# A change to a kernel

A Trainium2 kernel in raw Bass. Each change is traced through the code before it is run; then its result is given, and at the end why.

## The inputs

From the reference program:

~~~python
kernel_name = 'mk_sandwich_d4_jaxref_r8_ea86f2'
~~~

The reference program's inputs, by name, type and shape:

~~~text
L0_attn_x: float32 [8, 512, 128]
L0_attn_wq_w: float32 [128, 128]
L0_attn_wq_b: float32 [128]
L0_attn_wk_w: float32 [128, 128]
L0_attn_wk_b: float32 [128]
L0_attn_wv_w: float32 [128, 128]
L0_attn_wv_b: float32 [128]
L0_attn_wo_w: float32 [128, 128]
L0_attn_wo_b: float32 [128]
L0_attn_qn_w: float32 [8]
L0_attn_kn_w: float32 [8]
L0_ffn_w1_w: float32 [512, 128]
L0_ffn_w1_s: float32 [512]
L0_ffn_w2_w: float32 [512, 128]
L0_ffn_w2_s: float32 [512]
L0_ffn_h1_w: float32 [512, 512]
L0_ffn_h1_s: float32 [512]
L0_ffn_h2_w: float32 [512, 512]
L0_ffn_h2_s: float32 [512]
L0_ffn_w3_w: float32 [128, 512]
L0_ffn_w3_s: float32 [128]
L1_attn_W_qkv: float32 [384, 128]
L1_attn_b_qkv: float32 [384]
L1_ffn_norm_scale: float32 [128]
L1_ffn_gate_w: float32 [32, 128]
L1_ffn_gate_b: float32 [32]
L1_ffn_w1: float32 [32, 256, 128]
L1_ffn_b1: float32 [32, 256]
L1_ffn_w2: float32 [32, 128, 128]
L1_ffn_b2: float32 [32, 128]
L2_attn_norm_in_w: float32 [128]
L2_attn_conv_w: float32 [128, 1, 4]
L2_attn_conv_b: float32 [128]
L2_attn_q_w: float32 [128, 1024]
L2_attn_k_w: float32 [128, 1024]
L2_attn_v_w: float32 [128, 1024]
L2_attn_out_w: float32 [1024, 128]
L2_attn_alpha_w: float32 [128, 1024]
L2_attn_alpha_b: float32 [1024]
L2_attn_beta_w: float32 [128, 16]
L2_attn_beta_b: float32 [16]
L2_attn_head_norm_w: float32 [16, 64]
L2_attn_u1_w: float32 [128, 64]
L2_attn_u1_b: float32 [64]
L2_attn_u2_w: float32 [64, 128]
L2_attn_u2_b: float32 [128]
L2_attn_ff_norm_w: float32 [128]
L2_attn_ff_w1: float32 [128, 512]
L2_attn_ff_w3: float32 [128, 512]
L2_attn_ff_w2: float32 [512, 128]
L2_ffn_ln_w: float32 [128]
L2_ffn_Wg: float32 [128, 8]
L2_ffn_bg: float32 [8]
L2_ffn_W1a: float32 [8, 128, 512]
L2_ffn_b1a: float32 [8, 512]
L2_ffn_W1b: float32 [8, 128, 512]
L2_ffn_b1b: float32 [8, 512]
L2_ffn_W2: float32 [8, 512, 128]
L2_ffn_b2: float32 [8, 128]
L3_attn_Wq: float32 [128, 128]
L3_attn_bq: float32 [128]
L3_attn_Wdown: float32 [128, 32]
L3_attn_bdown: float32 [32]
L3_attn_Wup: float32 [32, 256]
L3_attn_bup: float32 [256]
L3_attn_Wout: float32 [128, 128]
L3_attn_bout: float32 [128]
L3_ffn_Wg: float32 [128, 8]
L3_ffn_gamma: float32 [8, 128]
L3_ffn_beta: float32 [8, 128]
L3_ffn_W1: float32 [8, 128, 512]
L3_ffn_b1: float32 [8, 512]
L3_ffn_W2: float32 [8, 512, 128]
L3_ffn_b2: float32 [8, 128]
~~~

## The kernel

This version passes the check below. Parts that the changes do not touch are left out, as marked.

~~~python
from contextlib import ExitStack
import numpy as np
import concourse.bass as bass
from concourse import mybir
F32 = mybir.dt.float32
I32 = mybir.dt.int32
ALU = mybir.AluOpType
ACT = mybir.ActivationFunctionType
AX = mybir.AxisListType
STAGES = (0, 1, 2, 3, 4, 5, 6, 7)
B, L, D = 8, 512, 128
P = 128
# ... lines 13 to 26 left out
class Core:
    def __init__(self, nc, ctx, A):
        self.nc, self.A = nc, A
        sb = lambda n, s: ctx.enter_context(nc.sbuf_tensor(n, s, F32))
        self.x = sb("x", [P, NT + TB, D])
        self.xn = sb("xn", [P, NT, D])
        self.xT = sb("xT", [P, (B + 1) * L])
        self.ident = sb("ident", [P, P])
        self.beta = sb("beta", [P, B, NT, 2])
        self.mhalf = sb("mhalf", [P, 64])
        self.sems = {}
# ... lines 38 to 43 stand in the diff
    def lasting_sem(self, name):
        if name not in self.sems:
            self.sems[name] = self.ctx.enter_context(self.nc.semaphore(name))
        return self.sems[name]
# ... lines 48 to 51 left out
class Stage:
# ... lines 53 to 56 left out
        core.stage_ctx, core.stage_tag, core.tokens = self.ctx, tag, {}
    def sb(self, name, shape, dt=F32):
        return self.ctx.enter_context(self.c.nc.sbuf_tensor(f"{self.tag}_{name}", shape, dt))
    def load(self, name, shape, group=0):
        t = self.sb(name, shape)
        self.loads.append((t, self.c.A[f"{self.tag}_{name}"], group))
        self.due[group] = self.c.load_counts[group] = self.c.load_counts.get(group, 0) + 16
        return t
    def issue_loads(self, sp):
        for t, src, group in self.loads:
            sp.dma_start(t[:], src).then_inc(self.c.lasting_sem(f"loaded{group}"), 16)
    def wait_loads(self, eng, group=0):
        eng.wait_ge(self.c.lasting_sem(f"loaded{group}"), self.due[group])
# ... lines 70 to 72 left out
    def __init__(self, st, name, eps, rms=False):
        self.st, self.eps, self.rms = st, eps, rms
# ... lines 75 to 108 left out
class Pre:
    def __init__(self, st, inner=None, eps=0.0, gamma=None, both=False, static=False):
        self.st, self.inner, self.gamma, self.both = st, inner, gamma, both
# ... lines 112 to 179 left out
    def pe(self, pe, b):
# ... lines 181 to 184 left out
        for n, src in enumerate(srcs):
# ... lines 186 to 190 left out
            if n == len(srcs) - 1:
                pe.drain().then_inc(self.y_free, 1)
    def act(self, a, b):
# ... lines 194 to 202 left out
        if self.both:
            a.drain().then_inc(self.t_free, 1)
            a.wait_ge(self.t_ready, 1)
            a.sem_clear(self.t_ready)
        a.activation(c.xT[:, bass.ds(b * L, L)], c.ps[7][:], ACT.Identity, scale=scale).then_inc(self.xT_ready, 1)
        a.drain().then_inc(self.t_free, 1)
class Post:
    def __init__(self, st):
        self.st = st
# ... lines 212 to 224 left out
def stage_ffn0(core):
    st = Stage(core, "f0")
# ... lines 227 to 243 left out
    with nc.Block() as block:
        @block.sync
        def _(sp):
            st.issue_loads(sp)
            sp.wait_ge(core.lasting_sem("zeros_ready"), 1)
            for xs, n in zip(core.xs, ROWS):
                for r in range(0, n, P * NT):
                    m = min(P * NT, n - r)
                    sp.dma_start(xs[r:r + m, :].rearrange("(p t) d -> p t d", p=P),
                                 core.xn[:, 0:m // P, :]).then_inc(core.lasting_sem("zeroed"), 16)
        @block.gpsimd
        def _(g):
            ch = Chain(g, core.lasting_sem("pool_chain"))
# ... lines 257 to 265 left out
        def _(pe):
# ... lines 267 to 281 left out
            with pe.Fori(0, B) as b:
                for m in range(1, HC):
                    up(m, c.xT[:, bass.ds(b * L, L)])
                for n, w in enumerate((h1, h2)):
# ... lines 286 to 295 left out
                    pe.drain().then_inc(h_free[n], 1)
# ... lines 297 to 310 left out
                pe.drain().then_inc(h_free[2], 1)
# ... lines 312 to 321 left out
        def _(a):
# ... lines 323 to 326 left out
            def silu(m):
# ... lines 328 to 333 left out
                a.drain().then_inc(free[i], 1)
            pre.act(a, 0)
            silu(0)
            with a.Fori(0, B) as b:
                for m in range(1, HC):
                    silu(m)
                for n, sc in enumerate((g1, g2)):
                    a.wait_ge(h_free[n + 1], 1)
                    a.sem_clear(h_free[n + 1])
                    for m in range(HC):
# ... lines 344 to 347 left out
                        a.drain().then_inc(free[m], 1)
# ... lines 349 to 359 left out
        def _(v):
            ch = Chain(v, core.lasting_sem("dve_chain"))
# ... lines 362 to 368 left out
            def gated(m):
# ... lines 370 to 376 left out
                d = v.drain()
# ... lines 378 to 421 left out
        self.sb = [-(-((n * L * topk + E * (blk - 1)) // blk) // self.BPS) for n in batches]
# ... lines 423 to 460 left out
def stage_routed(core, tag, inner, eps, residual, kind):
    st = Stage(core, tag)
    c, nc = core, core.nc
    s = lambda name: core.lasting_sem(f"{tag}_{name}")
    pl = PLANS[tag]
    E, K, FC, BLK, BPS, SB, G, RING, WR = pl.E, pl.topk, pl.FC, pl.blk, pl.BPS, pl.SB, pl.G, pl.ring, pl.wring
# ... lines 467 to 498 left out
        nb, c1 = st.sb("bias", [P, WR, BPS, 2]), st.sb("c1", [P, 1])
# ... lines 500 to 512 left out
    T_, Y_, R_, C_ = 4, 5, 6, 7
    xs = [c.xs[g][0:pl.sb[g] * L, :] for g in range(G)]
    os = [nc.dram_tensor(f"{tag}_rows_out{g}", (pl.sb[g] * L, D), F32, kind="Internal").ap() for g in range(G)]
# ... lines 516 to 541 left out
    with nc.Block() as block:
        @block.sync
        def _(sp):
            st.issue_loads(sp)
            def weights(k):
                g = pl.group(k)
                q = (k - pl.k0[g]) * BPS
                sp.wait_ge(map_ready, g + 1)
                if k >= WR:
                    sp.wait_ge(d_ps, (k - WR + 1) * FC)
                e = nc.values_load_multi_w_load_instructions(bmap[g][0:1, q:q + BPS], engines=(mybir.EngineType.SP,),
                                                             min_val=0, max_val=E - 1)[1]
                for j in range(BPS):
                    sp.dma_start(w[:, k % WR * BPS + j, :],
                                 c.A[f"{tag}_w"][bass.ds(e[j], 1), :, :].rearrange("o p n -> p (o n)")).then_inc(w_in[k % WR], 16)
            def rows_in(k):
                g = pl.group(k)
                r = (k - pl.k0[g]) * L
                sp.wait_ge(scattered[g], 16 * tiles[g] * K)
                if k >= RING:
                    sp.wait_ge(x_ps, k - RING + 1)
                sp.dma_start(xg[:, k % RING], xs[g][r:r + L, :].rearrange("(p t) d -> p t d", p=P)).then_inc(x_in[k % RING], 16)
# ... lines 564 to 573 left out
        def _(g):
            ch = Chain(g, core.lasting_sem("pool_chain"))
# ... lines 576 to 582 left out
            def gather(i, j, tile):
                n = j * TB + tile
                for k in range(K):
                    g.indirect_dma_start(out=back[:, n, k, :], out_offset=None, in_=os[i],
                                         in_offset=bass.IndirectOffsetOnAxis(ap=idx[i][:, n, k:k + 1], axis=0)).then_inc(got[j], 16)
# ... lines 588 to 745 left out
        def _(a):
            def turned(b, early=False):
# ... lines 748 to 751 left out
                a.activation(xTs[:, b % 2, :], c.ps[bank], ACT.Identity, scale=1.0 if relu else gamma[:, 0:1]).then_inc(xT_ready, 1)
# ... lines 753 to 778 left out
            def front(u):
                k, m, i = u // FC, u % FC, u % DEPTH
                a.wait_ge(a_ps, u + 1)
                if relu:
                    if u >= DEPTH:
                        a.wait_ge(d_ps, u - DEPTH + 1)
                    for j in range(BPS):
                        r = a.activation(h[:, i, cols(j)], c.ps[u % 4][:, cols(j)], ACT.Relu,
                                         bias=w[:, k % WR * BPS + j, pl.BA + m:pl.BA + m + 1])
# ... lines 788 to 792 left out
                if silu:
                    for j in range(BPS):
                        r = a.activation(ta[:, i, cols(j)], c.ps[bank][:, cols(j)], ACT.Silu,
                                         bias=w[:, k % WR * BPS + j, pl.BA + m:pl.BA + m + 1])
# ... lines 797 to 804 left out
                a.drain()
                a.activation(tc[:, i, :], ta[:, i, :], ACT.Sigmoid, scale=-1.702, bias=c1[:]).then_inc(ta_ready, 1)
# ... lines 807 to 851 left out
        def _(v):
            ch = Chain(v, core.lasting_sem("dve_chain"))
# ... lines 854 to 998 left out
            v.wait_ge(core.lasting_sem("zeroed"), 16 * core.zeroing)
# ... lines 1000 to 1067 left out
H, HD = 16, 8
# ... lines 1069 to 1074 left out
def stage_attn0(core):
    st = Stage(core, "a0")
# ... lines 1077 to 1102 left out
    def half(h):
        return slice(h * (P // 2), (h + 1) * (P // 2))
    with nc.Block() as block:
# ... lines 1106 to 1109 left out
        def _(g):
            ch = Chain(g, core.lasting_sem("pool_chain"))
# ... lines 1112 to 1331 left out
        def _(v):
            ch = Chain(v, core.lasting_sem("dve_chain"))
# ... lines 1334 to 1433 left out
def stage_attn1(core):
    st = Stage(core, "a1")
# ... lines 1436 to 1441 left out
    xn, xT = st.sb("xn", [P, 2, TB, D]), st.sb("xT", [P, 2, L])
# ... lines 1443 to 1453 left out
    with nc.Block() as block:
# ... lines 1455 to 1458 left out
        def _(g):
            ch = Chain(g, core.lasting_sem("pool_chain"))
# ... lines 1461 to 1470 left out
        def _(pe):
# ... lines 1472 to 1478 left out
            def queries(b):
                pe.wait_ge(xT_ready, b + 1)
                pe.matmul(c.ps[3][:], wq[:], xT[:, b % 2, :], start=True, stop=True).then_inc(q_ps, 1)
            def keys(b):
                pe.matmul(c.ps[2][:], wk[:], xT[:, b % 2, :], start=True, stop=True).then_inc(k_ps, 1)
# ... lines 1484 to 1547 left out
        def _(a):
            def copy_input(b):
                a.wait_ge(xT_ps, b + 1)
                a.activation(xT[:, b % 2, :], c.ps[7][:], ACT.Copy).then_inc(xT_ready, 1)
            def queries(b):
                a.wait_ge(q_ps, b + 1)
                a.activation(q[:], c.ps[3][:], ACT.Identity, bias=bq[:]).then_inc(q_ready, 1)
            def keys(b):
                a.wait_ge(k_ps, b + 1)
                a.activation(k[:], c.ps[2][:], ACT.Identity, bias=bk[:]).then_inc(k_ready, 1)
# ... lines 1558 to 1582 left out
        def _(v):
            ch = Chain(v, core.lasting_sem("dve_chain"))
# ... lines 1585 to 1644 left out
def stage_attn3(core):
    st = Stage(core, "a3")
# ... lines 1647 to 1659 left out
    xn, xT = st.sb("xn", [P, TB, D]), st.sb("xT", [P, L])
# ... lines 1661 to 1688 left out
    with nc.Block() as block:
# ... lines 1690 to 1693 left out
        def _(g):
            ch = Chain(g, core.lasting_sem("pool_chain"))
# ... lines 1696 to 1739 left out
        def _(pe):
# ... lines 1741 to 1748 left out
            def project(b):
# ... lines 1750 to 1752 left out
                pe.matmul(c.ps[3][0:LAT, :], wd[:], xT[:], start=True, stop=True).then_inc(lat_ps, 1)
# ... lines 1754 to 1762 left out
            def score_sums(n):
# ... lines 1764 to 1771 left out
                pe.drain().then_inc(qk_read, 1)
            def value_sums(n):
# ... lines 1774 to 1782 left out
                pe.drain().then_inc(pv_read, 1)
                if t == TB - 1:
                    pe.drain().then_inc(o_ps, 1)
# ... lines 1786 to 1817 left out
        def _(a):
            st.wait_loads(a)
            def input_norm(b):
# ... lines 1821 to 1823 left out
                for t in range(TB):
                    r = a.activation(xn[:, t, :], c.x[:, b * TB + t, :], ACT.Identity, scale=rstd[:, b % 2, t:t + 1],
                                     bias=shift[:, b % 2, t:t + 1])
                r.then_inc(xn_ready, 1)
            def copy_input(b):
                a.wait_ge(x_ps, b + 1)
                a.activation(xT[:], c.ps[3][:], ACT.Copy).then_inc(xT_ready, 1)
            def copy_latent(b):
                a.wait_ge(lat_ps, b + 1)
                a.activation(lat[:], c.ps[3][0:LAT, :], ACT.Identity, bias=bd[:]).then_inc(lat_ready, 1)
# ... lines 1834 to 1870 left out
        def _(v):
            ch = Chain(v, core.lasting_sem("dve_chain"))
# ... lines 1873 to 1881 left out
            def rotate(b):
# ... lines 1883 to 1892 left out
                half = HD // 2
# ... lines 1894 to 1907 left out
            def centre(n):
# ... lines 1909 to 1913 left out
                v.drain().then_inc(s_read, 1)
# ... lines 1915 to 1975 left out
DH, NPAIR = 64, 8
CH = 64
NC = L // CH
LEVELS = 6
KCONV = 4
# ... lines 1981 to 2003 stand in the diff
        @block.sync
        def _(sp):
            st.issue_loads(sp)
        @block.gpsimd
        def _(g):
            ch = Chain(g, core.lasting_sem("pool_chain"))
# ... lines 2010 to 2017 left out
        def _(pe):
# ... lines 2019 to 2026 left out
            def betas(b):
# ... lines 2028 to 2033 left out
                for u in range(NC):
                    for h in range(2):
                        r = pe.matmul(c.psum[h * DH:(h + 1) * DH, 6 + i, u * NPAIR:(u + 1) * NPAIR],
# ... lines 2037 to 2050 stand in the diff
            a.wait_ge(hp_zero, 1)
            a.sem_clear(hp_zero)
            def conv_in(b):
                i = b % 2
                a.wait_ge(t_ready[i], 1)
                a.sem_clear(t_ready[i])
                a.activation(hp[:, i, pad:], c.ps[4 + i], ACT.Identity, scale=gamma[:]).then_inc(hp_ready[i], 1)
            def silu(b):
                i = b % 2
# ... lines 2060 to 2070 stand in the diff
        @block.vector
        def _(v):
            ch = Chain(v, core.lasting_sem("dve_chain"))
            ch.reset()
            st.wait_loads(v)
            def first(b):
                n1.dve_stats(v, ch, rows_of(b))
# ... lines 2078 to 2094 left out
            def betas(b):
# ... lines 2096 to 2098 left out
                r = v.tensor_tensor(bt[:, b * NC:(b + 1) * NC, :], c.ps[6 + i][:, 0:NC * NPAIR].rearrange("p (u a) -> p u a", u=NC),
                                    bb[:].unsqueeze(1).broadcast_to((P, NC, NPAIR)), ALU.add)
# ... lines 2101 to 2118 left out
            v.drain().then_inc(b_ready, 1)
    st.ctx.close()
def stage_delta(core):
    st = Stage(core, "e")
    c, nc, s = core, core.nc, core.sem
    load = st.load
    HC = CH // 2
    low = load("low", [P, LEVELS, HC])
    lowi = st.sb("lowi", [P, LEVELS, HC], I32)
    eye = load("eye", [P, CH])
    eyei = st.sb("eyei", [P, CH], I32)
    ow = load("ow", [P, NPAIR, D])
    hnw = load("hnw", [P, NPAIR])
    ones, hm = st.sb("ones", [P, DH]), st.sb("headmask", [P, 2])
    half_power = st.sb("half_power", [P, 16])
    W, hs = st.sb("w", [P, WCOLS]), st.sb("hs", [P, L])
    sq, kn, kqn, kdn = st.sb("sq", [P, 2, L]), st.sb("kn", [P, L]), st.sb("kqn", [P, 2, L]), st.sb("kdn", [P, 2, L])
    al, be, tail, tailn = st.sb("al", [P, L]), st.sb("be", [P, L]), st.sb("tail", [P, L]), st.sb("tailn", [P, L])
    k, kd, kdH, tH = st.sb("k", [P, L]), st.sb("kd", [P, 2, L]), st.sb("kdH", [P, 2, L]), st.sb("tH", [P, TB])
    N = st.sb("N", [P, LEVELS - 1, L])
    T, TT0, TT, TTH = (st.sb(n, [P, L]) for n in ("T", "TT0", "TT", "TTH"))
    Z, ZX, TX, NA = st.sb("Z", [P, NC, HC]), st.sb("ZX", [P, TB, CH]), st.sb("TX", [P, TB, CH]), st.sb("NA", [P, TB, CH])
    AT, ATX = st.sb("AT", [P, L]), st.sb("ATX", [P, TB, 4, CH])
    ket, bvn, bv = st.sb("ket", [P, NC, DH]), st.sb("bvn", [P, NC, DH]), st.sb("bv", [P, NC, DH])
    owp = st.sb("owp", [P, D])
    S, U = st.sb("S", [P, DH]), st.sb("U", [P, 2, DH])
    y, ysq = st.sb("y", [P, L]), st.sb("ysq", [P, L])
    ssb, rk = st.sb("ssb", [P, 2, TB, 2]), st.sb("rk", [P, TB, 2])
    rq = [st.sb(f"rq{n}", [P, 2 * TB]) for n in range(3)]
    su, sums = st.sb("su", [P, TB, 2]), st.sb("sums", [P, 4 * TB])
# ... lines 2149 to 2155 stand in the diff
    d_ps, at_free, gr0_ps, gr_ps, gr_fwd, gr_free = s("diag_ps"), s("AT_free"), s("gram0_ps"), s("gram_ps"), s("gram_seen"), s("gram_free")
    n_ready, lv_ready = s("N_ready"), s("scaled_ready")
    z_ps, z_ready = [s(f"Z{h}_ps") for h in range(2)], [s(f"Z{h}_ready") for h in range(2)]
# ... lines 2159 to 2165 left out
    Z_, T_, G_, H_, O_, Q_, K_, X_ = range(8)
    LAST = B * NPAIR
    UNROLL = 13
    def half(h):
        return slice(h * DH, (h + 1) * DH)
    def chunk(u):
        return slice(u * CH, (u + 1) * CH)
# ... lines 2173 to 2178 left out
    def tails(l, of=tail):
        if l == 0:
            return al[:]
# ... lines 2182 to 2188 left out
    eyes = eye[:].unsqueeze(1).broadcast_to((P, NC, CH))
    with nc.Block() as block_:
        @block_.sync
# ... lines 2192 to 2201 stand in the diff
        def _(g):
            ch = Chain(g, core.lasting_sem("pool_chain"))
            ch.reset()
# ... lines 2205 to 2217 left out
            def hidden(i):
                g.tensor_copy(hs[:], c.xT[:, bass.ds((i % B) * L, L)]).then_inc(hs_ready, 1)
# ... lines 2220 to 2224 left out
            def gated_queries():
                g.wait_ge(al_ready, 1)
                g.sem_clear(al_ready)
                return g.tensor_tensor(kdn[:, 1, :], kqn[:, 1, :], al[:], ALU.mult)
            def gated_keys():
                g.wait_ge(kq_ready, 1)
                g.sem_clear(kq_ready)
                return g.tensor_tensor(kdn[:, 0, :], kqn[:, 0, :], al[:], ALU.mult)
# ... lines 2233 to 2256 left out
            with g.Fori(0, LAST + 1) as i:
# ... lines 2258 to 2270 left out
                g.tensor_copy(owp[:], ow[:, bass.ds(((i + LAST - 1) % LAST) // B, 1), :].rearrange("p o d -> p (o d)"))
# ... lines 2272 to 2295 left out
        def _(pe):
# ... lines 2297 to 2356 left out
            def cross_z():
                pe.wait_ge(t_ready, 1)
                pe.sem_clear(t_ready)
                for t in range(TB):
                    for h in range(2):
                        r = pe.matmul(c.psum[half(h), Z_, chunk(t)], NA[half(h), t, :], T[half(h), chunk(2 * t)], start=True, stop=True)
                r.then_inc(zx_ps, 1)
            def cross_t():
# ... lines 2365 to 2368 left out
                for t in range(TB):
                    for h in range(2):
                        r = pe.matmul(c.psum[half(h), Z_, chunk(TB + t)], ZX[half(h), t, :], TTH[half(h), chunk(2 * t + 1)],
                                      start=True, stop=True)
                r.then_inc(tx_ps, 1)
            def solve(t):
# ... lines 2375 to 2380 left out
                for h in range(2):
                    pe.matmul(c.psum[half(h), H_, P:P + DH], TTH[half(h), chunk(2 * t)], bv[half(h), 2 * t, :], start=True, stop=True)
                for h in range(2):
                    pe.matmul(c.psum[half(h), H_, P + DH:2 * P], TX[half(h), t, :], bv[half(h), 2 * t, :], start=True, stop=False)
                for h in range(2):
                    r = pe.matmul(c.psum[half(h), H_, P + DH:2 * P], TTH[half(h), chunk(2 * t + 1)], bv[half(h), 2 * t + 1, :],
                                  start=False, stop=True)
                r.then_inc(u_ps, 1)
            def state_and_output(t):
                pe.wait_ge(u_ready, 1)
                pe.sem_clear(u_ready)
                if t + 1 < TB:
                    for n in range(2):
                        for h in range(2):
                            r = pe.matmul(c.psum[half(h), H_, 2 * P:2 * P + DH], ket[half(h), 2 * t + n, :], U[half(h), n, :],
                                          start=(n == 0), stop=(n == 1))
                    r.then_inc(s_ps, 1)
                for h in range(2):
                    pe.matmul(c.psum[half(h), O_, block(t)], U[half(h), 0, :], ATX[half(h), t, 0:2, :],
                              start=(t == 0), stop=False, skip_group_check=True)
                for h in range(2):
                    r = pe.matmul(c.psum[half(h), O_, chunk(2 * t + 1)], U[half(h), 1, :], ATX[half(h), t, 2, :],
# ... lines 2403 to 2405 left out
            def from_state(t):
# ... lines 2407 to 2411 left out
                for n in range(2):
                    for h in range(2):
                        r = pe.matmul(c.psum[half(h), H_, chunk(n)], kdH[half(h), 0, chunk(2 * t + n)], S[half(h), :],
                                      start=True, stop=True)
                r.then_inc(p_ps, 1)
                for h in range(2):
                    pe.matmul(c.psum[half(h), O_, block(t)], S[half(h), :], kdH[half(h), 1, block(t)],
                              start=True, stop=False, skip_group_check=True)
            def project_q():
# ... lines 2421 to 2424 left out
                pe.matmul(c.ps[Q_][:], W[:, 0:P], hs[:], start=True, stop=True)
            def project_k():
                pe.matmul(c.ps[K_][:], W[:, P:2 * P], hs[:], start=True, stop=True).then_inc(qk_ps, 1)
            def sums_by_head(of, at, t, done):
                for bank, other in ((X_, 0), (K_, 1)):
                    for h in range(2):
                        a = 1 - h if other else h
                        r = pe.matmul(c.psum[half(a), bank, 2 * at:2 * at + 2], of[half(h), chunk(2 * t + a)], hm[half(h), :],
# ... lines 2433 to 2435 left out
            def square_sums():
                pe.wait_ge(sq_ready, 1)
                pe.sem_clear(sq_ready)
# ... lines 2439 to 2449 stand in the diff
                for h in range(2):
                    r = pe.matmul(c.psum[half(h), X_, :], ones[:], sq[:, h, :], start=True, stop=True)
                r.then_inc(rk_ps, 1)
# ... lines 2453 to 2464 stand in the diff
                    sums_by_head(ysq, t, t, sy_ps if t + 1 == TB else None)
            def output():
                pe.wait_ge(sums_read, 1)
                pe.sem_clear(sums_read)
                pe.wait_ge(bv_read, 1)
                pe.sem_clear(bv_read)
                for t in range(TB):
                    for h in range(2):
                        r = pe.matmul(c.ps[Q_ + h][:, block(t)], y[half(h), block(t)],
                                      owp[half(h), :], start=True, stop=True)
                r.then_inc(out_ps, 1)
            def keys_by_tokens():
                pe.wait_ge(ks_done, 1)
                pe.sem_clear(ks_done)
                for u in range(NC):
                    for h in range(2):
                        r = pe.matmul(c.psum[half(h), X_, chunk(u)], k[half(h), chunk(u)], eye[half(h), :], start=True, stop=True)
                r.then_inc(ke_ps, 1)
# ... lines 2483 to 2493 stand in the diff
            pe.sem_clear(bv_read)
            pe.sem_inc(out_ps, 1)
            pe.sem_inc(ke_ps, 1)
            def step():
# ... lines 2498 to 2517 left out
                state_and_output(1)
                project_k()
                from_state(2)
# ... lines 2521 to 2531 stand in the diff
                z_and_gram(4)
                key_norms()
                state_and_output(3)
# ... lines 2535 to 2541 left out
            with pe.Fori(0, (LAST + 1) // UNROLL):
# ... lines 2543 to 2548 left out
        def _(a):
# ... lines 2550 to 2554 left out
            def squares():
                a.wait_ge(qk_ps, 1)
                a.sem_clear(qk_ps)
                a.activation(sq[:], c.psum[:, Q_:Q_ + 2, :], ACT.Square)
            def raw_qk():
                a.activation(kqn[:, 1, :], c.ps[Q_][:], ACT.Copy)
# ... lines 2561 to 2571 stand in the diff
                a.sem_clear(token)
                if l == 0:
                    a.activation(T[:], c.ps[T_][:], ACT.Copy).then_inc(t_ready, 1)
                else:
                    a.activation(even(T[:], 1 << l), even(c.ps[T_][:], 1 << l), ACT.Copy).then_inc(t_ready, 1)
                    a.drain().then_inc(t_copied, 1)
            def z_copy():
                a.wait_ge(z_ps[0], 1)
                a.sem_clear(z_ps[0])
                a.activation(flat(Z[half(0)]), c.psum[half(1), Z_, 0:NC * HC], ACT.Copy).then_inc(z_ready[0], 1)
            def u_copy():
                a.wait_ge(u_ps, 1)
                a.sem_clear(u_ps)
                a.activation(flat(U), c.ps[H_][:, P:2 * P], ACT.Copy).then_inc(u_ready, 1)
# ... lines 2586 to 2592 stand in the diff
                a.sem_clear(ke_ps)
                a.activation(odd(k[:], 1), odd(kn[:], 1), ACT.Copy).then_inc(k_free, 1)
                a.activation(flat(ket), c.ps[X_][:], ACT.Copy).then_inc(ket_ready, 1)
                a.wait_ge(kd_free, 1)
# ... lines 2597 to 2609 left out
                raw_qk()
                z_copy()
                t_copy(2)
                u_copy()
# ... lines 2614 to 2620 stand in the diff
                a.wait_ge(o_ps, 1)
                a.sem_clear(o_ps)
                a.activation(y[:], c.ps[O_][:], ACT.Copy)
                a.activation(ysq[:], c.ps[O_][:], ACT.Square).then_inc(y_ready, 1)
# ... lines 2625 to 2643 left out
        def _(v):
            ch = Chain(v, core.lasting_sem("dve_chain"))
# ... lines 2646 to 2650 left out
            for h in range(2):
                v.memset(hm[half(h), h:h + 1], 1.0)
# ... lines 2653 to 2655 left out
            v.tensor_tensor(ow[:], ow[:], hnw[:].unsqueeze(2).broadcast_to((P, NPAIR, D)), ALU.mult)
# ... lines 2657 to 2673 left out
            def z_copy():
                v.wait_ge(z_ps[1], 1)
                v.sem_clear(z_ps[1])
                v.tensor_copy(flat(Z[half(1)]), c.psum[half(0), Z_, 0:NC * HC]).then_inc(z_ready[1], 1)
            def transposed(l):
# ... lines 2679 to 2683 left out
                for h in range(2):
                    lo = h * DH
                    r = v.transpose(chunks(TTH[lo:lo + HC, :])[:, :, HC:], chunks(T[lo + HC:lo + DH, :])[:, :, 0:HC])
                r.then_inc(tt_ready, 1)
            def state(t):
                v.wait_ge(s_ps, 1)
                v.sem_clear(s_ps)
                new = c.ps[H_][:, 2 * P:2 * P + DH]
# ... lines 2692 to 2698 left out
            def accumulate(i, h, ts):
                for t in ts:
                    acc = c.xn[:, bass.ds(((i + B - 2) % B) * TB + t, 1), :].rearrange("p o d -> p (o d)")
                    r = v.scalar_tensor_tensor(acc, c.ps[Q_ + h][:, block(t)], su[:, t, h:h + 1], acc, ALU.mult, ALU.add)
                return r
            def sums_in():
                v.wait_ge(ss_ps, 4)
                v.sem_clear(ss_ps)
                ch.link(v.tensor_copy(sums[:], c.ps[K_][:, 0:4 * TB]))
                v.sem_inc(sums_read, 1)
# ... lines 2709 to 2718 left out
                                       c.ident[:].unsqueeze(1).broadcast_to((P, TB, P)),
                                       rk[:, :, h:h + 1].broadcast_to((P, TB, P)), ALU.mult)
            def normed_keys():
# ... lines 2722 to 2730 stand in the diff
                v.wait_ge(bv_moved, 1)
                v.sem_clear(bv_moved)
                v.wait_ge(v_ps, 1)
# ... lines 2734 to 2736 left out
                beta = flat(c.beta[:, :, :, :].rearrange("p a t h -> p a (t h)"))[
                    :, bass.ds(((i % LAST) // B) * B * NC + (i % B) * NC, NC)]
                v.tensor_tensor(bvn[:], c.ps[Q_].rearrange("p (u d) -> p u d", d=DH),
                                beta.unsqueeze(2).broadcast_to((P, NC, DH)), ALU.mult).then_inc(bv_read, 1)
# ... lines 2741 to 2743 left out
            key_scales(1).then_inc(rk_ready, 1)
            normed_keys()
            values(0)
            with v.Fori(0, LAST + 1) as i:
# ... lines 2748 to 2787 left out
                key_scales(1).then_inc(rk_ready, 1)
# ... lines 2789 to 2795 left out
                ch.link(v.scalar_tensor_tensor(sums[:, 0:2 * TB], c.ps[K_][:, 0:2 * TB], 1.0 / DH, rq[0][:], ALU.mult, ALU.add))
                v.sem_inc(sums_read, 1)
                v.scalar_tensor_tensor(su[:].rearrange("p t h -> p (t h)"), c.ps[X_][:, 0:2 * TB], 1.0 / DH,
# ... lines 2799 to 2812 left out
def stage_delta_out(core):
    st = Stage(core, "g")
# ... lines 2815 to 2825 left out
    pair = lambda name: [s(f"{name}{i}") for i in range(2)]
# ... lines 2827 to 2833 left out
    with nc.Block() as block:
# ... lines 2835 to 2838 left out
        def _(g):
            ch = Chain(g, core.lasting_sem("pool_chain"))
# ... lines 2841 to 2947 left out
        def _(a):
            st.wait_loads(a)
            def copy_input(b):
# ... lines 2951 to 2954 left out
                a.drain().then_inc(x_read[i], 1)
            def gate_silu(b):
# ... lines 2957 to 2959 left out
                a.activation(g1[:, i, :], c.ps[2 + i][0:RANK, :], ACT.Silu, bias=u1b[:]).then_inc(g1_ready[i], 1)
# ... lines 2961 to 2977 left out
            a.activation(gs[:].rearrange("p b t d -> p (b t d)"), gs[:].rearrange("p b t d -> p (b t d)"),
                         ACT.Sigmoid).then_inc(gate_ready, 1)
# ... lines 2980 to 2985 left out
        def _(v):
            ch = Chain(v, core.lasting_sem("dve_chain"))
# ... lines 2988 to 2997 left out
            def gate_sum(b):
# ... lines 2999 to 3003 left out
                v.drain().then_inc(g2_read[i], 1)
# ... lines 3005 to 3060 left out
def network(nc, A, out):
    with ExitStack() as ctx:
        core = Core(nc, ctx, A)
        x_loaded, stored = core.lasting_sem("x_loaded"), core.lasting_sem("stored")
        zeros_ready = core.lasting_sem("zeros_ready")
        with nc.Block() as block:
            @block.sync
            def _(sp):
                sp.dma_start(core.x[:, 0:NT, :], A["x"].rearrange("(t p) d -> p t d", p=P)).then_inc(x_loaded, 16)
                sp.dma_start(core.ident[:], A["ident"]).then_inc(x_loaded, 16)
                sp.wait_ge(x_loaded, 32)
# ... lines 3072 to 3078 left out
        with nc.Block() as block:
            @block.sync
            def _(sp):
                sp.dma_start(out.rearrange("(t p) d -> p t d", p=P), core.x[:, 0:NT, :]).then_inc(stored, 16)
                sp.wait_ge(stored, 16)
def kmajor(w):
    k, n = w.shape
    return w.reshape(k // P, P, n).transpose(1, 0, 2)
def columns(v):
    return v.reshape(-1, P).T
def rows(v):
    return np.broadcast_to(v.reshape(1, -1), (P, v.size))
def layout(I):
    A = {"x": I["L0_attn_x"].reshape(B * L, D), "ident": np.eye(P, dtype=np.float32)}
    f = lambda n: I["L0_attn_" + n]
    lag = QB + np.arange(P)[:, None] % QB - np.arange(KW)[None, :]
    early = (np.arange(P)[:, None] < QB) & (np.arange(KW)[None, :] < QB)
    seen = (lag >= 0) & (lag < WIN)
    A.update(a0_wqk=np.concatenate([f("wq_w").T, f("wk_w").T], 1),
             a0_wv=f("wv_w").T.reshape(D, H // 2, 2, HD).transpose(0, 2, 1, 3).reshape(D, 2, D // 2),
             a0_bqk=rows(np.concatenate([f("wq_b"), f("wk_b")])), a0_bvc=np.broadcast_to(f("wv_b")[:, None], (P, P)),
             a0_nw=np.tile(np.stack([f("qn_w"), f("kn_w")], 1), (H, 1)), a0_wo=f("wo_w").T, a0_bo=rows(f("wo_b")),
             a0_headmask=np.tile(np.repeat(np.eye(H // 2, dtype=np.float32), HD, axis=0), (2, 1)),
             a0_window=np.where(np.stack([seen, seen & ~early], 1), 0.0, NEG).astype(np.float32))
    f = lambda n: I["L0_ffn_" + n]
    A.update(f0_w1=f("w1_w").T, f0_w2=f("w2_w").T, f0_s1=columns(f("w1_s")), f0_s2=columns(f("w2_s")),
             f0_g1=columns(f("h1_s")), f0_g2=columns(f("h2_s")), f0_h1=kmajor(f("h1_w").T),
             f0_h2=kmajor(f("h2_w").T), f0_w3=kmajor(f("w3_w").T), f0_s3=rows(f("w3_s")))
    w, bias = I["L1_attn_W_qkv"], I["L1_attn_b_qkv"]
    i = np.arange(P)
    A.update(a1_wq=w[0:D].T, a1_wk=w[D:2 * D].T, a1_wv=w[2 * D:].T, a1_bq=columns(bias[0:D]),
             a1_bk=columns(bias[D:2 * D]), a1_bv=rows(bias[2 * D:]),
             a1_causal=np.where(i[None, :] <= i[:, None], 0.0, NEG).astype(np.float32))
# ... lines 3112 to 3123 stand in the diff
        col = slot // m * 2 * m + m + slot % m
        masks.append(np.arange(P)[:, None] % CH // m == col[None, :] // m - 1)
    A.update(e_hnw=columns(f("head_norm_w").reshape(-1)), e_low=np.stack(masks, 1).astype(np.float32), e_ow=f("out_w").reshape(NPAIR, P, D).transpose(1, 0, 2),
             e_eye=np.tile(np.eye(CH, dtype=np.float32), (2, 1)))
    A.update(g_u1=f("u1_w"), g_u1b=f("u1_b").reshape(RANK, 1), g_u2=f("u2_w"), g_u2b=rows(f("u2_b")),
             g_w1=f("ff_w1"), g_w3=f("ff_w3"), g_w2=kmajor(f("ff_w2")), g_gamma=columns(f("ff_norm_w")))
    f = lambda n: I["L3_attn_" + n]
    up, bup = f("Wup").reshape(LAT, H, 2, HD), f("bup").reshape(H, 2, HD)
    A.update(a3_wq=f("Wq"), a3_bqk=rows(np.stack([f("bq"), bup[:, 0].reshape(D)])).reshape(P, 2, D),
             a3_wd=f("Wdown"), a3_bd=f("bdown").reshape(LAT, 1),
             a3_wkv=up.transpose(0, 2, 1, 3).reshape(LAT, 2 * D), a3_bv=rows(bup[:, 1].reshape(D)),
             a3_wo=f("Wout"), a3_bo=rows(f("bout")))
    inv = (1.0 / 10000.0 ** (np.arange(0, HD, 2, dtype=np.float32) / HD)).astype(np.float32)
    ang = (np.arange(L, dtype=np.float32)[:, None] * inv[None, :]).astype(np.float32)
    tiles = lambda a: a.astype(np.float32).reshape(TB, P, HD).transpose(1, 0, 2)
    A.update(a3_cos=tiles(np.concatenate([np.cos(ang), np.cos(ang)], 1)),
             a3_sin=tiles(np.concatenate([-np.sin(ang), np.sin(ang)], 1)))
    chunks = lambda w: w.reshape(w.shape[0], -1, P, w.shape[2]).transpose(0, 2, 1, 3).reshape(w.shape[0], P, -1)
    def routed(tag, parts, down):
        p = PLANS[tag]
        A[f"{tag}_w"] = np.concatenate(parts, 2)
        A[f"{tag}_wd"] = down.transpose(1, 0, 2)
        A[f"{tag}_tri"] = (i[:, None] < i[None, :]).astype(np.float32)
        A[f"{tag}_thr"] = rows(np.arange(p.most * p.BPS, dtype=np.float32) * p.blk)
        A[f"{tag}_iblk"] = rows(np.arange(max(p.sb) * p.BPS, dtype=np.float32))
    f = lambda n: I["L1_ffn_" + n]
    A.update(m1_gate=f("gate_w").T, m1_gate_b=rows(f("gate_b")), m1_b2=f("b2"), m1_gamma=columns(f("norm_scale")))
# ... lines 3151 to 3153 left out
    A.update(m2_gate=f("Wg"), m2_gate_b=rows(f("bg")), m2_b2=f("b2"), m2_gamma=columns(f("ln_w")))
    routed("m2", [f("W1a"), f("W1b"), chunks(f("b1a")[:, :, None]), chunks(f("b1b")[:, :, None])], chunks(f("W2")))
    f = lambda n: I["L3_ffn_" + n]
    A.update(m3_gate=f("Wg"), m3_gate_b=np.zeros((P, 8), np.float32), m3_b2=f("b2"))
    routed("m3", [f("W1"), chunks(f("b1")[:, :, None]), f("gamma")[:, :, None], f("beta")[:, :, None]], chunks(f("W2")))
    return A
def kernel(**inputs):
# ... lines 3161 to 3163 left out
    arrays = {f"in_{k}": np.ascontiguousarray(a) for k, a in layout({k: np.asarray(a) for k, a in inputs.items()}).items()}
    A = {k[3:]: nc.dram_tensor(k, a.shape, F32, kind="ExternalInput").ap() for k, a in arrays.items()}
    out = nc.dram_tensor("out_0", (B * L, D), F32, kind="ExternalOutput").ap()
    network(nc, A, out)
    r = run_bass_kernel_spmd(nc, [arrays], core_ids=[0])
    return r.results[0]["out_0"].reshape(B, L, D)
~~~

## The check

Each version is built for the chip and then run in the instruction-level simulator with its race detector on. The run must end, and the outputs must be finite and agree with the reference within bounds. A version can fail by a data race, a semaphore race, a deadlock, NaN or inf, wrong values, a read of memory that it has not written, or a refusal by the build. The simulator fills memory that was never written with NaN and refuses most reads of bytes that still belong to an earlier tile. The race detector takes semaphore waits and drains, with what follows from them, as order. Queue order serves between TensorE's matmuls and transposes, except in the row-tile case below; on another engine it does not order a compute instruction's write after an earlier compute instruction's read, whatever the distance. It also counts as data races, when nothing orders them, two engines on one PSUM bank and 32-partition quadrant, reads included; two matmuls from different row tiles of one tiling mode into one bank and quadrant; and two Pool instructions in which different Q7 cores both read or both write the same 16 partitions, the cores being counted from each operand's start partition. A wait on an engine's compute instruction covers its earlier compute instructions. Most reads of SBUF or PSUM bytes last written under another tensor's name are refused, padding included.

## Change 1, to the kernel above

~~~diff
--- before.py
+++ after.py
@@ -38,6 +38,7 @@
         self.load_counts = {}
         self.ctx = ctx
         self.xs = [nc.dram_tensor(f"rows_in{g}", (n, D), F32, kind="Internal").ap() for g, n in enumerate(ROWS)]
+        self.be_rows = nc.dram_tensor("beta_rows", (B * NPAIR, 2 * L), F32, kind="Internal").ap()
         self.zeroing = sum(-(-n // (P * NT)) for n in ROWS)
         self.psum = ctx.enter_context(nc.psum_tensor("psum", [P, 8, L], F32))
         self.ps = [self.psum[:, i, :] for i in range(8)]
@@ -1981,23 +1982,27 @@
 TURNS = B * NPAIR // 2
 DELTA_EPS = 1e-6
 RANK = 64
-WCOLS = 5 * P + 2
+WCOLS = 4 * P + 1
 def stage_delta_in(core):
     st = Stage(core, "d")
     c, nc, s = core, core.nc, core.sem
     gamma, cw, cb = st.load("gamma", [P, 1]), st.load("cw", [P, KCONV]), st.load("cb", [P, 1])
     bw, bb = st.load("betaw", [P, 2 * NPAIR]), st.load("betab", [P, NPAIR])
+    bbr = st.load("betar", [2 * NPAIR, 1])
     n1, n2 = Norm(st, "pre", LN_EPS), Norm(st, "inner", DELTA_EPS, rms=True)
     y1, y2 = st.sb("y1", [P, TB, D]), st.sb("y2", [P, 2, TB, D])
     pad = KCONV - 1
     hp = st.sb("hp", [P, 2, pad + L])
     cv = st.sb("cv", [P, 4, L])
     bt = st.sb("bt", [P, B * NC, NPAIR])
+    br = st.sb("br", [2 * NPAIR, B * L])
     y_ready = [s(f"y{i}_ready") for i in range(2)]
     t_ready, hp_ready = [s(f"turned{i}_ready") for i in range(2)], [s(f"conv_in{i}_ready") for i in range(2)]
     cv_ready, hs_ready = [s(f"conv{i}_ready") for i in range(2)], [s(f"hs{i}_ready") for i in range(2)]
     b_ps, b_ready, b_read = [s(f"beta{i}_ps") for i in range(2)], s("betas_ready"), [s(f"beta{i}_read") for i in range(2)]
     hp_zero = s("hp_zero")
+    br_ps, br_read, br_ready = [s(f"rows{i}_ps") for i in range(2)], [s(f"rows{i}_read") for i in range(2)], s("rows_ready")
+    be_stored = core.lasting_sem("beta_stored")
     def rows_of(b):
         return lambda t: c.x[:, b * TB + t, :]
     with nc.Block() as block:
@@ -2037,14 +2042,23 @@
                                       c.xT[:, b * L + u * CH:b * L + (u + 1) * CH], bw[:, h * NPAIR:(h + 1) * NPAIR],
                                       start=True, stop=True)
                 r.then_inc(b_ps[i], 1)
+            def beta_rows(b):
+                i = b % 2
+                if b >= 2:
+                    pe.wait_ge(br_read[i], 1)
+                    pe.sem_clear(br_read[i])
+                pe.matmul(c.ps[i][0:2 * NPAIR, :], bw[:], c.xT[:, b * L:(b + 1) * L], start=True, stop=True).then_inc(br_ps[i], 1)
             turn(0)
             for b in range(B):
                 if b + 1 < B:
                     turn(b + 1)
                 betas(b)
+                beta_rows(b)
             for i in range(2):
                 pe.wait_ge(b_read[i], 1)
                 pe.sem_clear(b_read[i])
+                pe.wait_ge(br_read[i], 1)
+                pe.sem_clear(br_read[i])
         @block.scalar
         def _(a):
             st.wait_loads(a)
@@ -2060,11 +2074,26 @@
                 a.wait_ge(cv_ready[i], 1)
                 a.sem_clear(cv_ready[i])
                 a.activation(c.xT[:, b * L:(b + 1) * L], cv[:, 2 * i + 1, :], ACT.Silu, bias=cb[:]).then_inc(hs_ready[i], 1)
+            def beta_rows(b):
+                i = b % 2
+                a.wait_ge(br_ps[i], 1)
+                a.sem_clear(br_ps[i])
+                a.activation(br[:, b * L:(b + 1) * L], c.ps[i][0:2 * NPAIR, :], ACT.Identity, bias=bbr[:]).then_inc(br_read[i], 1)
             conv_in(0)
             for b in range(B):
                 if b + 1 < B:
                     conv_in(b + 1)
                 silu(b)
+                if b:
+                    beta_rows(b - 1)
+            beta_rows(B - 1)
+            a.drain()
+            a.activation(br[:], br[:], ACT.Sigmoid).then_inc(br_ready, 1)
+            a.wait_ge(br_ready, 1)
+            a.sem_clear(br_ready)
+            for h in range(2):
+                a.dma_start(c.be_rows[:, h * L:(h + 1) * L].rearrange("(a b) n -> a b n", b=B),
+                            br[h * NPAIR:(h + 1) * NPAIR, :].rearrange("a (b n) -> a b n", b=B)).then_inc(be_stored, 16)
             a.wait_ge(b_ready, 1)
             a.sem_clear(b_ready)
             a.activation(c.beta[:], bt[:].rearrange("p (t h) a -> p a t h", h=2), ACT.Sigmoid)
@@ -2149,7 +2178,8 @@
     w_ready, w_free, hs_ready, hs_free = s("w_ready"), s("w_free"), s("hs_ready"), s("hs_free")
     qk_ps, sq_ready, ss_ps, ss_ready, root_ready = s("qk_ps"), s("sq_ready"), s("ss_ps"), s("ss_ready"), s("root_ready")
     sums_read = s("sums_read")
-    rk_ready, rk_ps, ab_ps, al_ready, be_ready = s("rk_ready"), s("rk_ps"), s("ab_ps"), s("alpha_ready"), s("beta_ready")
+    rk_ready, rk_ps, ab_ps, al_ready = s("rk_ready"), s("rk_ps"), s("ab_ps"), s("alpha_ready")
+    be_ready, be_free = s("beta_ready"), s("beta_free")
     kq_ready, kq_pe, kd_ready = s("kq_ready"), s("kq_to_pe"), s("kd_ready")
     v_ps, bv_read, bv_moved = s("v_ps"), s("v_read"), s("bv_moved")
     k_free, kd_free, even_ready, kn_free, kd_read = s("k_free"), s("kd_free"), s("even_ready"), s("kn_free"), s("kd_read")
@@ -2192,10 +2222,19 @@
         def _(sp):
             st.issue_loads(sp)
             sp.dma_start(W[:], c.A["e_w"][0:P, :]).then_inc(w_ready, 16)
+            sp.wait_ge(core.lasting_sem("beta_stored"), 32)
+            for h in range(2):
+                sp.dma_start(be[half(h), :], c.be_rows[0:1, h * L:(h + 1) * L].broadcast_to((DH, L))).then_inc(be_ready, 16)
             with sp.Fori(0, LAST + 1) as i:
+                sp.wait_ge(be_free, 1)
+                sp.sem_clear(be_free)
+                for h in range(2):
+                    sp.dma_start(be[half(h), :], c.be_rows[bass.ds((i + 1) % LAST, 1), h * L:(h + 1) * L].broadcast_to((DH, L))).then_inc(be_ready, 16)
                 sp.wait_ge(w_free, 1)
                 sp.sem_clear(w_free)
                 sp.dma_start(W[:], c.A["e_w"][bass.ds((((i + 1) % LAST) // B) * P, P), :]).then_inc(w_ready, 16)
+            sp.wait_ge(be_free, 1)
+            sp.sem_clear(be_free)
             sp.wait_ge(w_free, 1)
             sp.sem_clear(w_free)
         @block_.gpsimd
@@ -2439,11 +2478,8 @@
                 for n in range(2):
                     for t in range(TB):
                         sums_by_head(sq[:, n, :], n * TB + t, t, ss_ps if n * TB + t + 1 == 2 * TB else None)
-            def project_gate(n):
-                if n:
-                    pe.wait_ge(sums_read, 1)
-                    pe.sem_clear(sums_read)
-                pe.matmul(c.ps[Q_ + n][:], W[:, (2 + n) * P:(3 + n) * P], hs[:], start=True, stop=True).then_inc(ab_ps, 1)
+            def project_gate():
+                pe.matmul(c.ps[Q_][:], W[:, 2 * P:3 * P], hs[:], start=True, stop=True).then_inc(ab_ps, 1)
             def key_norms():
                 pe.wait_ge(rk_ready, 1)
                 pe.sem_clear(rk_ready)
@@ -2453,12 +2489,14 @@
             def project_v():
                 for u in range(NC):
                     for h in range(2):
-                        r = pe.matmul(c.psum[half(h), Q_, chunk(u)], hs[:, chunk(u)], W[:, 4 * P + h * DH:4 * P + (h + 1) * DH],
+                        r = pe.matmul(c.psum[half(h), Q_, chunk(u)], hs[:, chunk(u)], W[:, 3 * P + h * DH:3 * P + (h + 1) * DH],
                                       start=True, stop=True)
                 r.then_inc(v_ps, 1)
             def head_sums():
                 pe.wait_ge(kq_pe, 1)
                 pe.sem_clear(kq_pe)
+                pe.wait_ge(sums_read, 1)
+                pe.sem_clear(sums_read)
                 pe.wait_ge(y_ready, 1)
                 pe.sem_clear(y_ready)
                 for t in range(TB):
@@ -2483,11 +2521,12 @@
             project_q()
             project_k()
             square_sums()
-            project_gate(0)
-            project_gate(1)
+            project_gate()
             key_norms()
             pe.wait_ge(kq_pe, 1)
             pe.sem_clear(kq_pe)
+            pe.wait_ge(sums_read, 1)
+            pe.sem_clear(sums_read)
             pe.matmul(c.ps[T_][:], W[:, 0:P], hs[:], start=True, stop=True)
             project_v()
             pe.wait_ge(bv_read, 1)
@@ -2521,11 +2560,10 @@
                 z_and_gram(2)
                 square_sums()
                 t_step(2)
-                project_gate(0)
+                project_gate()
                 solve(2)
                 z_and_gram(3)
                 state_and_output(2)
-                project_gate(1)
                 from_state(3)
                 t_step(3)
                 solve(3)
@@ -2561,11 +2599,8 @@
                 a.activation(kn[:], c.ps[K_][:], ACT.Copy).then_inc(sq_ready, 1)
             def gate_alpha():
                 a.wait_ge(ab_ps, 1)
-                a.activation(al[:], c.ps[Q_][:], ACT.Sigmoid, bias=W[:, 5 * P:5 * P + 1]).then_inc(al_ready, 1)
-            def gate_beta():
-                a.wait_ge(ab_ps, 2)
                 a.sem_clear(ab_ps)
-                a.activation(be[:], c.ps[K_][:], ACT.Sigmoid, bias=W[:, 5 * P + 1:5 * P + 2]).then_inc(be_ready, 1)
+                a.activation(al[:], c.ps[Q_][:], ACT.Sigmoid, bias=W[:, 4 * P:4 * P + 1]).then_inc(al_ready, 1)
             def t_copy(l):
                 token = t_ps if l else t0_ready
                 a.wait_ge(token, 1)
@@ -2586,7 +2621,6 @@
             squares()
             raw_qk()
             gate_alpha()
-            gate_beta()
             a.sem_inc(bv_moved, 1)
             with a.Fori(0, LAST + 1) as i:
                 a.wait_ge(ke_ps, 1)
@@ -2614,7 +2648,6 @@
                 gate_alpha()
                 z_copy()
                 t_copy(3)
-                gate_beta()
                 u_copy()
                 z_copy()
                 a.activation(flat(bv), flat(bvn), ACT.Copy).then_inc(bv_moved, 1)
@@ -2722,9 +2755,10 @@
                 v.wait_ge(rk_ps, 1)
                 v.sem_clear(rk_ps)
                 ch.link(v.tensor_tensor(kn[:], kn[:], c.ps[X_][:], ALU.mult))
-                v.wait_ge(be_ready, 1)
+                v.wait_ge(be_ready, 32)
                 v.sem_clear(be_ready)
                 ch.link(v.scalar_tensor_tensor(kqn[:, 0, :], kn[:], -1.0, be[:], ALU.mult, ALU.mult))
+                v.sem_inc(be_free, 1)
                 v.sem_inc(kq_pe, 1)
                 v.sem_inc(kq_ready, 1)
             def values(i):
@@ -3112,12 +3146,12 @@
     f = lambda n: I["L2_attn_" + n]
     A.update(d_gamma=columns(f("norm_in_w")), d_cw=f("conv_w").reshape(D, KCONV), d_cb=columns(f("conv_b")),
              d_betaw=f("beta_w").reshape(D, NPAIR, 2).transpose(0, 2, 1).reshape(D, 2 * NPAIR),
-             d_betab=np.repeat(f("beta_b").reshape(NPAIR, 2).T, DH, axis=0))
+             d_betab=np.repeat(f("beta_b").reshape(NPAIR, 2).T, DH, axis=0),
+             d_betar=f("beta_b").reshape(NPAIR, 2).T.reshape(2 * NPAIR, 1))
     pair = lambda w: w.reshape(w.shape[0], NPAIR, P).transpose(1, 0, 2)
-    each = lambda w: np.repeat(w.reshape(-1, 2 * NPAIR), DH, axis=1)
     perchan = lambda v: v.reshape(NPAIR, P, 1)
-    A["e_w"] = np.concatenate([pair(f("q_w")), pair(f("k_w")), pair(f("alpha_w")), pair(each(f("beta_w"))),
-                               pair(f("v_w")), perchan(f("alpha_b")), perchan(each(f("beta_b")))], 2).reshape(NPAIR * P, WCOLS)
+    A["e_w"] = np.concatenate([pair(f("q_w")), pair(f("k_w")), pair(f("alpha_w")),
+                               pair(f("v_w")), perchan(f("alpha_b"))], 2).reshape(NPAIR * P, WCOLS)
     slot = np.arange(CH // 2)
     masks = []
     for m in (1 << l for l in range(LEVELS)):
~~~

### Trace

1. Hunks in diff order.
 - Core gains DRAM `beta_rows` [64, 1024].
 - `WCOLS` goes from 642 to 513.
 - `stage_delta_in` gains `bbr` [16,1], `br` [16, 4096] (16 KiB per partition), the semaphores `br_ps`, `br_read`, `br_ready` and the lasting `beta_stored`.
 - PE gains `beta_rows` on banks 0 and 1. ACT gains copies, an in-place Sigmoid and two stores.
 - `stage_delta` gains `be_free`. SP loads `be` by DMA, two per trip, into `be_ready`.
 - `project_gate` shrinks to one matmul on bank Q_, and its `sums_read` wait moves to `head_sums` and the prologue.
 - `project_v` columns shift, and `gate_beta` disappears on ACT. DVE waits `be_ready` at 32 and increments `be_free`.
 - The host packs `e_w` without beta and adds `d_betar`.

2. Column packing. q 0:128, k 128:256, alpha 256:384, v 384:512, alpha bias 512, so 513 columns. `W[:, 2 * P:3 * P]`, `3 * P + h * DH` and `4 * P:4 * P + 1` agree with it.

3. Row values. `bw` column h*8+a is head half h of pair a; `d_betar` uses the same order. `br[h*8+a, b*512+n]` goes to row a*8+b, column h*512+n. The load uses row `(i + 1) % LAST`, with pair row//8 and batch row%8, matching the W load and the `beta` slice in `values`. The first load takes row 0, and trip 63 takes row 0 again. Values are right.

4. Operands. The matmul contracts 128 partitions to M=16, N=512, one full bank at partition 0. The ACT bias is [16,1] on the same partitions. The second store starts at partition 8, with partitions kept in dim 0 of the SBUF pattern. All legal.

5. Counts for `br_ps`/`br_read`. For i=0, b is 0,2,4,6: four increments. PE waits at b=2,4,6 and once at the end: four. ACT clears `br_ps` before the activation that raises `br_read`, and PE's next increment waits for that. Does the order hang? PE `beta_rows(2)` needs ACT `beta_rows(0)`, which ACT issues after `silu(1)` and before `silu(2)`; PE's own `betas(2)` already needs `silu(2)`. No cycle in the printed lines.

6. `br` read after write. `a.drain()` stands before the Sigmoid, and `a.wait_ge(br_ready, 1)` before the stores. Good. DRAM reads by SP follow `sp.wait_ge(core.lasting_sem("beta_stored"), 32)`, the total of both stores.

7. `be_ready`/`be_free`. Loads: one prologue pair plus 65 trips is 66 pairs. `normed_keys` runs once before the loop and presumably once per trip, 66. SP waits are 65 + 1 = 66. DVE waits the full 32, clears, and increments `be_free` only after `ch.link` on the reader. The next DMAs follow SP's clear. No semaphore race here.

8. Lifetime of `br`. Who waits for the two stores before `st.ctx.close()` frees `br`? Nobody in stage d; only SP waits, in the next stage. Stage d puts `br` near offset 20 KiB (gamma..betar small, y1 2 KiB, y2 4, hp 4, cv 8, bt 2, plus norms), 16 KiB long. Stage e reaches `kdn`, `al`, `be`, `tail`, `tailn`, `k` at roughly 20 to 35 KiB if the space is reused. `be` is guarded by SP's wait, but `al` is written by ACT after only `ab_ps`, which hangs on the W load issued before the `beta_stored` wait. An ACT drain does not wait for DMA data; the Trainium skill's DMA page names the completion semaphore as the ordering available. The passing code itself carries a separate `zeroed` wait across stages. This is a probable data race, depending on addresses and on what a block's end does.

9. The waits that went with `gate_beta`. In the old code, ACT ran `gate_alpha` (reads `c.ps[Q_]`), then `gate_beta` with `.then_inc(be_ready, 1)`. DVE waited on `be_ready`, then raised `kq_pe`. A wait on an ACT compute instruction covers its earlier compute instructions, so `kq_pe` on PE also meant that the alpha read of bank Q_ was over. Now `be_ready` comes from SP's DMAs. Is the Q_ read still ordered before the next Q_ write?

10. Prologue by hand. PE: `project_q`, `project_k`, `square_sums`, `project_gate()` into Q_ with `ab_ps`, `key_norms` (waits `rk_ready`, from DVE), then `kq_pe` (DVE), `sums_read` (DVE), the T_ matmul, and `project_v()`, which writes `c.psum[half(h), Q_, chunk(u)]`. ACT: `squares`, `raw_qk`, `gate_alpha` reading `c.ps[Q_][:]`, then `al_ready`.
 The only printed waiter on `al_ready` is Pool. DVE's route to `kq_pe` is `ss_ps`, `rk_ps`, then `be_ready` from DMA; none needs `gate_alpha`. `sq_ready` is raised by the kn copy before it. No printed edge joins the alpha read to `project_v`'s write. That is a write after read on one bank and all quadrants, between ACT and PE.

11. Does the loop repeat this? `kq_pe` is waited in `head_sums`. ACT's later `t_copy(3)` and `u_copy` follow `gate_alpha`, and PE waits on their tokens before later work, which orders the loop trip. The prologue has no such copies. Lines left out in DVE's prologue could hold another wait, but those between the PE instructions are printed.

12. Moved `sums_read`. `sums_in` reads K_ and raises it; `head_sums` waits and clears, then DVE raises it again after the head sums, and `output` consumes that. The two increments are separated by the `sy_ps` dependency. Fine.

13. Weighing. Values, shapes and counts hold. Two order faults stand: the lost ACT-to-PE edge over bank Q_ in the stage e prologue, and `br` freed with its stores unwaited. Both are data races on every schedule as a detector sees them. The forecast is a reported data race.

Verdict before the run: it fails with a data race (chance of passing: 10 in 100).

### Result

The version failed with a data race.

~~~text
RaceCondition: Single-core race (core 0)
WRITE(e_k) without proper synchronization with prior op READ(d_br) that updates beta_stored to 16, but this WRITE only waited on beta_stored >= 0 since its last clear or decrement (16 increments before that are not counted). The prior op is SDMA packets on HWDGE queue of Activation (qActDynamicHW) engines 0,1,2,3,4,5,6,7 (#56 on engine 0).
Prior Instruction I-18176 : ACT DMACopy out=[dt.float32@beta_rows_set:[[1024, 64], [1, 1], [1, 512]]] in=[dt.float32@d_br_set:[[4096, 8], [512, 8], [1, 512]]] queue=qActDynamicHW mode=Copy oob_is_err=True cce_op=AluOpType.bypass single_packet=False ant_dge_precooked=False  update:S[beta_stored]+=16
Current Instruction I-18634 :  PL Memset out=[dt.float32@e_k_set:[[512, 128], [1, 512]]] mode=Const constant=0 
~~~

## Trying a fix

Step 8 found this. The two ACT stores read `d_br` and raise `beta_stored` by 16 each, but only stage e's SP waits; the Pool memset of `e_k` counts 0 of them. Stage d must wait for all 32 before freeing `br`. Steps 9 and 10 name a second lost order, mended too.

~~~diff
--- before.py
+++ after.py
@@ -2095,4 +2095,5 @@
                 a.dma_start(c.be_rows[:, h * L:(h + 1) * L].rearrange("(a b) n -> a b n", b=B),
                             br[h * NPAIR:(h + 1) * NPAIR, :].rearrange("a (b n) -> a b n", b=B)).then_inc(be_stored, 16)
+            a.wait_ge(be_stored, 32)
             a.wait_ge(b_ready, 1)
             a.sem_clear(b_ready)
@@ -2180,5 +2181,5 @@
     sums_read = s("sums_read")
     rk_ready, rk_ps, ab_ps, al_ready = s("rk_ready"), s("rk_ps"), s("ab_ps"), s("alpha_ready")
-    be_ready, be_free = s("beta_ready"), s("beta_free")
+    be_ready, be_free, al_read = s("beta_ready"), s("beta_free"), s("alpha_read")
     kq_ready, kq_pe, kd_ready = s("kq_ready"), s("kq_to_pe"), s("kd_ready")
     v_ps, bv_read, bv_moved = s("v_ps"), s("v_read"), s("bv_moved")
@@ -2602,4 +2603,6 @@
                 a.sem_clear(ab_ps)
                 a.activation(al[:], c.ps[Q_][:], ACT.Sigmoid, bias=W[:, 4 * P:4 * P + 1]).then_inc(al_ready, 1)
+            def gate_read():
+                a.drain().then_inc(al_read, 1)
             def t_copy(l):
                 token = t_ps if l else t0_ready
@@ -2622,4 +2625,5 @@
             raw_qk()
             gate_alpha()
+            gate_read()
             a.sem_inc(bv_moved, 1)
             with a.Fori(0, LAST + 1) as i:
@@ -2649,4 +2653,5 @@
                 z_copy()
                 t_copy(3)
+                gate_read()
                 u_copy()
                 z_copy()
@@ -2756,4 +2761,6 @@
                 v.sem_clear(rk_ps)
                 ch.link(v.tensor_tensor(kn[:], kn[:], c.ps[X_][:], ALU.mult))
+                v.wait_ge(al_read, 1)
+                v.sem_clear(al_read)
                 v.wait_ge(be_ready, 32)
                 v.sem_clear(be_ready)
~~~

ACT now ends stage d only after both stores have landed, and the block's end likely carries that order to Pool. `al_read` is raised where `gate_beta` raised `be_ready`, once before the loop and once per trip, and `normed_keys` takes it before `kq_pe`, so `project_v` again follows the alpha read of bank Q_. Risks are one more semaphore and a further order lost with the second gate matmul or with the new `be` loads. Passing is more likely than not. Chance of passing: 77 in 100.

The patched version passed the check.

The pass confirms that waiting for 32 on `beta_stored` inside stage d's block orders the later Pool write; the version was not run on a chip. The wait need not stand before `br` is freed, as the try has it: one that comes before every later write over the bytes of `br` would serve too. The `al_read` lines were not tested alone. They restore order in the prologue, but in the loop, where step 11 finds other order, they add more than is shown to be needed. ACT's beta Sigmoid no longer overlaps the stores. The change stays whole.

## Why change 1 failed

The rule is on the Trainium skill's DMA page: only the full completion count shows that a DMA has finished. A wait that stands on SP alone orders SP, not the Pool engine. The stores are new, so the passing kernel had nothing here to protect.

A chip could be harmed too: nothing there holds the memset behind the DMA's reads, so zeros could reach `beta_rows`. How often is not run.

The trace in hindsight. The forecast was right. Step 8 decided it: it has `br` freed with unwaited stores, and lists `k` among the overlaps. Its estimate of 20 to 35 KiB recounts well: by the printed shapes, without padding, `k` starts 33132 bytes into stage e's tensors, inside `br`. It took `al` as the likely writer, and the message names `e_k`; that was a choice of example. The address of `br` rested partly on norm buffers in left-out lines, and step 12's `sy_ps` order on left-out DVE lines. The result settles that a block's end does not cover ACT's open DMAs. Steps 9 and 10, the lost order on bank Q_ in the prologue, are not tested by this message; the patched version orders that read with `al_read`. A version with only the store wait added is not run.

To carry over. When a change adds a DMA store out of a stage-local buffer, find a wait for its full count that comes before every later write over that buffer's bytes, not only before the stored data is read. A wait before the buffer's context closes is the simple form, where the block's end carries the order to the other engines. When a removed instruction carried a semaphore, check which earlier reads on its engine that semaphore also covered.
